# A change to a kernel

A Trainium2 kernel in raw Bass. Each change is traced through the code before it is run; then its result is given, and at the end why.

## The inputs

From the reference program:

~~~python
kernel_name = 'mk_gnn_resnorm_d4_gnn_r8_202e2d'
~~~

The reference program's inputs, by name, type and shape:

~~~text
x: float32 [256, 768]
src: int32 [4096]
dst: int32 [4096]
edge_type_3: int32 [4096]
L0_gnn_query_embs: float32 [8, 64, 768]
L0_gnn_W_rel1: float32 [3, 768, 768]
L0_gnn_W_root1: float32 [768, 768]
L0_gnn_b1: float32 [768]
L0_gnn_W_rel2: float32 [3, 768, 768]
L0_gnn_W_root2: float32 [768, 768]
L0_gnn_b2: float32 [768]
L0_gnn_Wg: float32 [768, 1536]
L0_gnn_bg: float32 [768]
L0_gnn_Wq: float32 [768, 1536]
L0_gnn_bq: float32 [768]
L1_gnn_W1: float32 [768, 768]
L1_gnn_b1: float32 [768]
L1_gnn_W2: float32 [768, 768]
L1_gnn_b2: float32 [768]
L2_gnn_W: float32 [768, 768]
L2_gnn_b: float32 [768]
L3_gnn_W1: float32 [3, 768, 768]
L3_gnn_q1: float32 [768, 4]
L3_gnn_k1: float32 [768, 4]
L3_gnn_b1: float32 [768]
L3_gnn_W2: float32 [3, 768, 768]
L3_gnn_q2: float32 [768, 1]
L3_gnn_k2: float32 [768, 1]
L3_gnn_b2: float32 [768]
~~~

## The kernel

This version passes the check below. Parts that the changes do not touch are left out, as marked.

~~~python
from contextlib import ExitStack
import concourse.bass as bass
from concourse import mybir
P = 128
N = 256
NM = N // P
F = 768
FC = F // P
FH = F // 2
E = 4096
EC = E // P
R = 3
B = 8
NB = N // B
L = 64
LH = 32
NJ = 4
JS = NB // NJ
STEPS = B * JS
HEADS = (4, 1)
BANKS = 8
RING_PRE = 3
RING_POST = 5
HOT = 4
ATT = 4
BIG = 1e30
EPS = 1e-5
EPS_Z = 1e-16
SLOPE = 0.2
ALU = mybir.AluOpType
ACT = mybir.ActivationFunctionType
AX = mybir.AxisListType
F32 = mybir.dt.float32
F32R = mybir.dt.float32r
F16 = mybir.dt.float16
BF16 = mybir.dt.bfloat16
I32 = mybir.dt.int32
WEIGHTS = (["WgT_q"] + [f"Wrel1_{r}" for r in range(R)] + ["Wroot1", "WgT_h", "WqT_h", "WqT_q"]
           + [f"Wrel2_{r}" for r in range(R)] + ["Wroot2", "WgT_h", "WqT_h", "WqT_q"]
           + ["gcn1", "gcn2"] + [f"W1T_{r}" for r in range(R)] + ["gcn3"] + [f"W2T_{r}" for r in range(R)]
           + [f"W1_{r}" for r in range(R)] + [f"W2_{r}" for r in range(R)])
PRE = 15
def weight_slot(i):
    return i % RING_PRE if i < PRE else (i - PRE) % RING_POST
def weight_before(i):
    for k in range(i - 1, -1, -1):
        if weight_slot(k) == weight_slot(i):
            return k
    return None
def weight_uses(i):
    return sum(weight_slot(k) == weight_slot(i) for k in range(i + 1))
def plan_tiles():
    t = [(("A", m, h), "AV"[h]) for m in range(NM) for h in range(2)]
    t += [(("qg", c, h), "V") for c in range(4) for h in range(2)]
    for g in range(2):
# ... lines 56 to 58 left out
        t += [(("Y", g, r, m, h), "AV"[h]) for r in range(R) for m in range(NM) for h in range(2)]
        t += [(("agg", g, c), "AV"[c % 2]) for c in range(FC)]
        t += [(("hg", g, m, h), "V") for m in range(NM) for h in range(2)]
        t += [(("alpha", g, c), "A") for c in range(FC)]
    t += [(("back", m, h), "V") for m in range(NM) for h in range(2)]
    t += [(("xT", 0, c), "AV"[c % 2]) for c in range(FC)]
    t += [(("Yg", 0, m, h), "AV"[h]) for m in range(NM) for h in range(2)]
    t += [(("agg", 2, c), "AV"[c % 2]) for c in range(FC)]
    t += [(("Yg", 1, m, h), "AV"[h]) for m in range(NM) for h in range(2)]
    t += [(("out", 0, m, h), "V") for m in range(NM) for h in range(2)]
    t += [(("wqk", 0), "A")]
    t += [(("xT", 1, c), "AV"[c % 2]) for c in range(FC)]
    t += [(("Yg", 2, m, h), "AV"[h]) for m in range(NM) for h in range(2)]
    t += [(("out", 1, m, h), "V") for m in range(NM) for h in range(2)]
    t += [(("wqk", 1), "A")]
    t += [(("xT", 2, c), "AV"[c % 2]) for c in range(FC)]
    for k in range(2):
        t += [(("QN", k), "A"), (("KT", k), "A")]
# ... lines 77 to 85 left out
TILES = plan_tiles()
NUMBER = {name: i for i, (name, _) in enumerate(TILES)}
DRAINS = {name: sum(e == TILES[i][1] for _, e in TILES[:i + 1]) for name, i in NUMBER.items()}
def build(nc, a, out):
    ctx = ExitStack()
    with ctx:
        def sem(name):
            return ctx.enter_context(nc.semaphore(name))
        def sb(name, shape, dt=F32, stack=ctx):
            return stack.enter_context(nc.sbuf_tensor(name, shape, dt))
        W = sb("weight_slots", [P, RING_PRE, FC, F])
        HA = sb("colsA", [P, FC, N])
        HB = sb("colsB", [P, FC, N])
        XT = sb("x_cols", [P, FC, N])
        QX = sb("qi_cols_or_x_rows", [P, NM * F])
        TY = sb("tanh_cols_or_y_rows", [P, NM * F])
        Y = sb("products", [P, NM, R, F])
        Acnt = sb("edge_counts", [P, NM, R, N])
        AnT = sb("mean_weights_T", [P, NM, R, N])
        AgT = sb("gcn_weights_T", [P, NM, N])
        ident = sb("ident", [P, P])
        sel = sb("gate_select", [P, JS, P], F32R)
        ones4 = sb("ones_per_node", [P, NJ])
        bcol = sb("bias_cols", [P, 5, FC])
        qk = [sb(f"qk{k}", [P, FC, 2 * HEADS[k]]) for k in range(2)]
        wqk = [sb(f"wqk{k}", [P, FC, R * 2 * HEADS[k]]) for k in range(2)]
        QN = sb("q_of_node", [P, NM, R * 2 * HEADS[0]])
        KT = sb("k_rows", [R * 2 * HEADS[0], N])
        idxf = sb("edge_floats", [P, 3, EC])
        comb = sb("edge_rel_src", [P, EC])
        cnt = sb("counts", [P, NM, 8])
# ... lines 117 to 120 left out
        early, late = ExitStack(), ExitStack()
        Mt = sb("gate_moving", [P, B, 2, F], F32R, early)
        qrep = sb("q_replicated", [P, 2, 2, F], F32, early)
        att = sb("gate_attention", [P, ATT, 2, F], F32, early)
        early.close()
        Wx = sb("weight_slots_late", [P, RING_POST - RING_PRE, FC, F], F32, late)
        U = sb("edge_scores", [P, NM, HEADS[0], R, N], F32, late)
        PT = sb("edge_weights_T", [P, NM, HEADS[0], R, N], F32, late)
        late.close()
        def flat(t):
            return t[:, :, :].rearrange("p c n -> p (c n)")
# ... lines 132 to 143 left out
        hg_hi = [Y[:, 0, m, :] for m in range(NM)]
        hg_lo = [Y[:, 1, m, :] for m in range(NM)]
        qiT = QX[:, :].rearrange("p (c n) -> p c n", c=FC)
# ... lines 147 to 149 left out
        yrows = TY[:, :].rearrange("p (m f) -> p m f", m=NM)
        brow = flat(XT).rearrange("p (m f) -> p m f", m=NM)
        xplus = [[Y[:, m, 2, :] for m in range(NM)]] * 2 + [
            [flat(HB)[:, m * F:(m + 1) * F] for m in range(NM)]]
        hide = AnT
        elu_m = U[:, 0, 0:2, :, :].rearrange("p h r n -> p (h r n)")
        Mt_graph = Mt[:, :, :, :].rearrange("p b h f -> p b (h f)")
        ps = ctx.enter_context(nc.psum_tensor("ps", [P, BANKS, 512], F32))
        gsum = [ps[:, 3 * i:3 * i + 3, :].rearrange("p b n -> p (b n)") for i in range(2)]
        gqi = [ps[:, 6 + i, 0:FC * NB].rearrange("p (c n) -> p c n", c=FC) for i in range(2)]
        def wslot(i):
            s = weight_slot(i)
            return W[:, s, :, :] if s < RING_PRE else Wx[:, s - RING_PRE, :, :]
        def psum(name, width, parts=P):
            return ps[0:parts, NUMBER[name] % BANKS, 0:width]
        tile_full = sem("tile_full")
        drained = {"A": sem("drained_by_act"), "V": sem("drained_by_dve")}
# ... lines 167 to 172 left out
        const_made = sem("const_made")
# ... lines 174 to 180 left out
        qg_hi_ready = sem("qg_hi_ready")
        qg_placed = sem("qg_placed")
        hg_hi_ready = sem("hg_hi_ready")
        hg_in = [sem(f"hg_in{b}") for b in range(B)]
        hg_placed = sem("hg_placed")
        qrep_in = [sem(f"qrep_in{u}") for u in range(2)]
        sum_ready = sem("sum_ready")
        sig_ready = sem("sig_ready")
        prod_ready = sem("prod_ready")
        prods_summed = sem("prods_summed")
        qi_copied = sem("qi_copied")
        tanh_ready = sem("tanh_ready")
        h_out = sem("h_out")
        dve_chain = sem("dve_chain")
# ... lines 195 to 207 left out
        def wait_drained(eng, *names):
            most = {}
            for name in names:
                e = TILES[NUMBER[name]][1]
                most[e] = max(most.get(e, 0), DRAINS[name])
            for e, n in most.items():
                eng.wait_ge(drained[e], n)
        def wait_full(eng, name):
            eng.wait_ge(tile_full, NUMBER[name] + 1)
        @block.sync
        def _(sp):
            for k, name in enumerate(("dst", "src", "etype")):
                sp.dma_start(idx[:, k, :], a[name].rearrange("(p c) -> p c", p=P)).then_inc(ints_in, 16)
            def load(i):
                before = weight_before(i)
                if before is not None:
                    sp.wait_ge(weights_used, before + 1)
                sp.dma_start(wslot(i), a[WEIGHTS[i]].rearrange("(c p) n -> p c n", p=P)).then_inc(
                    weight_in[weight_slot(i)], 16)
            qT_rows = a["qT"].rearrange("(c p) n -> p c n", p=P)
            for k in range(2):
                sp.dma_start(qT[k], qT_rows[:, 3 * k:3 * k + 3, :]).then_inc(q_in, 16)
            sp.dma_start(bg_row[:, :], a["bg"]).then_inc(small_in, 16)
            load(0)
            sp.dma_start(XT[:, :, :], a["xT"].rearrange("(c p) n -> p c n", p=P)).then_inc(x_in, 16)
            load(1)
            sp.dma_start(bcol[:, :, :], a["bias_cols"]).then_inc(small_in, 16)
            for k in range(2):
                sp.dma_start(qk[k][:, :, :], a[f"qk{k}"]).then_inc(small_in, 16)
            q_rows = a["q"].rearrange("(b h l) f -> b l h f", h=2, l=LH)
            def place_q(g, b, u):
                for n in range(NJ):
                    sp.dma_start(qrep[n * LH:(n + 1) * LH, u, :, :],
                                 q_rows[bass.ds(b, 1), :, :, :].rearrange("o l h f -> (o l) h f")).then_inc(
                        qrep_in[u], 16)
            for i in range(2, 9):
                load(i)
            for g in range(2):
                if g == 1:
                    for i in range(9, PRE + 1):
                        load(i)
                for u in range(2):
                    if g == 1:
                        sp.wait_ge(prod_ready, STEPS + JS * (u - 1))
                    place_q(g, u, u)
                with sp.Fori(1, B // 2) as i2:
                    for u in range(2):
                        sp.wait_ge(prod_ready, i2 * (2 * JS) + (STEPS * g + JS * (u - 1)))
                        place_q(g, i2 * 2 + u, u)
            for i in range(PRE + 1, len(WEIGHTS)):
                if i == PRE + RING_PRE:
                    sp.wait_ge(h_out, 2 * FC + 1)
                    for k in range(2):
                        sp.dma_start(brow[:, k, :], a[f"brow{k}"].partition_broadcast(P)).then_inc(brow_in, 16)
                load(i)
                if WEIGHTS[i] == "W2T_2":
                    sp.wait_ge(xplus_ready, 1)
                    sp.dma_start(brow[:, 0, :], a["brow2"].partition_broadcast(P)).then_inc(brow_in, 16)
            for m in range(NM):
                sp.wait_ge(x_ready, NM * 3 + m + 1)
                sp.dma_start(out[m * P:(m + 1) * P, :], xrows[:, m, :]).then_inc(out_done, 16)
            sp.wait_ge(out_done, 16 * NM)
        @block.gpsimd
        def _(pool):
            pool.iota(iota_i, [[1, F]], base=0, channel_multiplier=0).then_inc(iota_made, 1)
            pool.memset(ident[:, :], 0.0).then_inc(const_made, 1)
            pool.memset(ones4[:, :], 0.0).then_inc(const_made, 1)
            pool.wait_ge(const_made, 2)
            pool.affine_select(out=ident[:, :], in_=ident[:, :], compare_op=ALU.not_equal, fill=1.0, base=0,
                               pattern=[[-1, P]], channel_multiplier=1).then_inc(const_made, 1)
            for n in range(NJ):
                pool.wait_ge(const_made, 3 + n)
                pool.memset(ones4[n * LH:(n + 1) * LH, n:n + 1], 1.0).then_inc(const_made, 1)
            pool.wait_ge(const_made, 7)
            pool.memset(ones_row[:, :], 1.0).then_inc(const_made, 1)
            pool.wait_ge(const_made, 8)
            pool.memset(epsc[:, :], EPS).then_inc(const_made, 1)
            wait_drained(pool, ("qg", 3, 1))
            for part, rows in ((0, qg_hi), (1, qg_lo)):
                for b2 in range(2):
                    for h in range(2):
                        p0 = (2 * b2 + h) * LH
                        dst = Mt[part * LH:(part + 1) * LH, b2:B:2, h, :].bitcast(F32)
                        pool.dma_start(dst, rows[p0:p0 + LH, :, :]).then_inc(qg_placed, 16)
            pool.wait_ge(qg_placed, 16 * 8)
            pool.sem_inc(prods_summed, ATT)
            for g in range(2):
                for m in range(NM):
                    wait_drained(pool, ("hg", g, m, 1))
                    for q in range(B // NM):
                        b = m * (B // NM) + q
                        for part, rows in ((2, hg_hi), (3, hg_lo)):
                            for h in range(2):
                                pool.dma_start(Mt[part * LH:(part + 1) * LH, b, h, :].bitcast(F32),
                                               rows[m][q * NB:(q + 1) * NB, :]).then_inc(hg_in[b], 16)
                for b in range(B):
                    pool.wait_ge(hg_in[b], 64 * (g + 1))
                    pool.sem_inc(hg_placed, 1)
            for k in range(3):
                pool.wait_ge(x_ready, NM * (k + 1))
                pool.wait_ge(brow_in, 16 * (2 if k < 2 else 3))
                if k == 2:
                    wait_drained(pool, ("Yr", 0, R - 1, NM - 1, 1))
                for m in range(NM):
                    ins = pool.tensor_tensor(xplus[k][m], xrows[:, m, :], brow[:, k % 2, :], ALU.add)
                    if m == NM - 1:
                        ins.then_inc(xplus_ready, 1)
        @block.tensor
        def _(pe):
            weight = [0]
            def next_weight(name):
                i = weight[0]
                assert WEIGHTS[i] == name, (WEIGHTS[i], name)
                pe.wait_ge(weight_in[weight_slot(i)], 16 * weight_uses(i))
                weight[0] += 1
                return wslot(i)
            def acquire(name):
                i = NUMBER[name]
                if i >= BANKS:
                    wait_drained(pe, TILES[i - BANKS][0])
            def rows_half(name, cols, w, m, h, extra=None):
                acquire(name)
                if extra is not None:
                    pe.matmul(psum(name, FH), extra[0], extra[1], start=True, stop=False)
                for c in range(FC):
                    mm = pe.matmul(psum(name, FH), cols(c, m), w[:, c, h * FH:(h + 1) * FH],
                                   start=(c == 0 and extra is None), stop=(c == FC - 1))
                mm.then_inc(tile_full, 1)
                return mm
            def cols_chunk(name, c, pairs):
                acquire(name)
                for k, (w, x) in enumerate(pairs):
                    mm = pe.matmul(psum(name, N), w[:, c * P:(c + 1) * P], x,
                                   start=(k == 0), stop=(k == len(pairs) - 1))
                mm.then_inc(tile_full, 1)
            def used():
                pe.drain().then_inc(weights_used, 1)
            def of(t):
                return lambda c, m: t[:, c, m * P:(m + 1) * P]
            def edge_chunk(c, u, first, last):
                pe.wait_ge(hot_ready, c + 1)
                for m in range(NM):
                    for h in range(2):
                        mm = pe.matmul(psum(("A", m, h), FH), hot[u][:, F + m * P:F + (m + 1) * P],
                                       hot[u][:, h * FH:(h + 1) * FH], start=first, stop=last,
                                       skip_group_check=True)
                mm.then_inc(hot_used, 1)
                return mm
# ... lines 356 to 388 left out
            for g in range(2):
# ... lines 390 to 409 left out
                    for h in range(2):
                        rows_half(("hg", g, m, h), of(HA), w, m, h)
                used()
                def gate_sum(b, j, t, k):
                    if j == 0:
                        pe.wait_ge(hg_placed, b + (B * g + 1))
                    pe.wait_ge(sig_ready, t - 1)
                    for n in range(3):
                        mm = pe.matmul(gsum[k % 2][:, n * 512:(n + 1) * 512], sel[:, j, :],
                                       Mt_graph[:, bass.ds(b, 1), n * 512:(n + 1) * 512], start=True, stop=True)
                    mm.then_inc(sum_ready, 1)
                def gate_reduce(b, u, j, t, k):
                    if j == 0:
                        pe.wait_ge(qi_copied, b + B * g)
                    pe.wait_ge(prod_ready, t + 1)
                    for c in range(FC):
                        for h in range(2):
                            mm = pe.matmul(gqi[u][:, c, j * NJ:(j + 1) * NJ],
                                           att[:, k % ATT, h, c * P:(c + 1) * P], ones4[:, :],
                                           start=(h == 0), stop=(h == 1))
                    mm.then_inc(prods_summed, 1)
                def gate_pair(i2, last):
                    for k in range(2 * JS):
                        if not (last and k == 2 * JS - 1):
                            k1 = k + 1
                            gate_sum(i2 * 2 + k1 // JS, k1 % JS, i2 * (2 * JS) + (STEPS * g + k1), k1)
                        gate_reduce(i2 * 2 + k // JS, k // JS, k % JS, i2 * (2 * JS) + (STEPS * g + k), k)
                wait_drained(pe, ("hg", g, NM - 1, 1))
                pe.wait_ge(sel_made, 4)
                if g == 0:
                    pe.wait_ge(qg_placed, 16 * 8)
                pe.wait_ge(hg_placed, B * g + 1)
                for n in range(3):
                    mm = pe.matmul(gsum[0][:, n * 512:(n + 1) * 512], sel[:, 0, :],
                                   Mt_graph[:, 0, n * 512:(n + 1) * 512], start=True, stop=True)
                mm.then_inc(sum_ready, 1)
                with pe.Fori(0, B // 2 - 1) as i2:
                    gate_pair(i2, False)
                gate_pair(B // 2 - 1, True)
                wh = next_weight("WqT_h")
                wq = next_weight("WqT_q")
                pe.wait_ge(qi_copied, B * (g + 1) + 1)
                for c in range(FC):
                    cols_chunk(("alpha", g, c), c, [(wh[:, k, :], HA[:, k, :]) for k in range(FC)]
                               + [(wq[:, k, :], qiT[:, k, :]) for k in range(FC)])
# ... lines 455 to 464 left out
            def x_to_cols(k):
                pe.wait_ge(x_ready, NM * (k + 1))
                for c in range(FC):
                    acquire(("xT", k, c))
                    for m in range(NM):
                        mm = pe.transpose(psum(("xT", k, c), N)[:, m * P:(m + 1) * P],
                                          xrows[:, m, c * P:(c + 1) * P], ident[:, :])
                    mm.then_inc(tile_full, 1)
                wait_drained(pe, ("xT", k, FC - 1), ("xT", k, FC - 2))
            def gcn_product(k, name, x):
                w = next_weight(name)
                for m in range(NM):
                    for h in range(2):
                        rows_half(("Yg", k, m, h), of(x), w, m, h)
                used()
                wait_drained(pe, ("Yg", k, 1, 0), ("Yg", k, 1, 1))
            def gcn_rows(k, slot):
                for m in range(NM):
                    for h in range(2):
                        acquire(("out", k, m, h))
                        for s in range(NM):
                            mm = pe.matmul(psum(("out", k, m, h), FH), AgT[:, s, m * P:(m + 1) * P],
                                           Y[:, s, slot, h * FH:(h + 1) * FH], start=(s == 0), stop=(s == NM - 1))
                        mm.then_inc(tile_full, 1)
            def qk_weights(k):
                C = 2 * HEADS[k]
                acquire(("wqk", k))
                for r in range(R):
                    w = next_weight(f"W{k + 1}T_{r}")
                    for c in range(FC):
                        o = c * R * C + r * C
                        for f in range(FC):
                            mm = pe.matmul(psum(("wqk", k), 512)[:, o:o + C], w[:, f, c * P:(c + 1) * P],
                                           qk[k][:, f, :], start=(f == 0), stop=(f == FC - 1))
                    if r == R - 1:
                        mm.then_inc(tile_full, 1)
                    used()
            x_to_cols(0)
            gcn_product(0, "gcn1", HB)
            wait_drained(pe, ("AgT", 1))
            for c in range(FC):
                cols_chunk(("agg", 2, c), c, [(Y[:, s, 0, :], AgT[:, s, :]) for s in range(NM)])
            wait_drained(pe, ("agg", 2, FC - 1), ("agg", 2, FC - 2))
            gcn_product(1, "gcn2", HA)
            gcn_rows(0, 1)
            qk_weights(0)
            x_to_cols(1)
            gcn_product(2, "gcn3", HB)
            gcn_rows(1, 0)
            qk_weights(1)
            x_to_cols(2)
            for k in range(2):
                H, C = HEADS[k], 2 * HEADS[k]
                x = (HB, HA)[k]
                if k == 1:
                    pe.wait_ge(h_out, 2 * FC + 2)
                wait_drained(pe, ("wqk", k))
                acquire(("QN", k))
                for m in range(NM):
# ... lines 524 to 559 left out
                for m in range(NM):
                    for h in range(2):
                        name = ("att", m, h) if k == 0 else ("out", 2, m, h)
                        acquire(name)
                        D = F // H if k == 0 else FH
# ... lines 565 to 582 left out
        def _(act):
            def drain_copy(name, dst, src):
                wait_full(act, name)
                act.activation(dst, src, ACT.Copy).then_inc(drained["A"], 1)
# ... lines 587 to 595 left out
            for g in range(2):
# ... lines 597 to 609 left out
                for m in range(NM):
                    for h in range(2):
                        wait_full(act, ("hg", g, m, h))
                        act.activation(hg_hi[m][:, h * FH:(h + 1) * FH].bitcast(F32R), psum(("hg", g, m, h), FH),
                                       ACT.Copy).then_inc(hg_hi_ready, 1)
                with act.Fori(0, B // 2) as i2:
                    for k in range(2 * JS):
                        act.wait_ge(sum_ready, i2 * (2 * JS) + (STEPS * g + k + 1))
                        act.wait_ge(prods_summed, i2 * (2 * JS) + (STEPS * g + k + 1))
                        act.activation(att[:, k % ATT, :, :].rearrange("p h f -> p (h f)"), gsum[k % 2],
                                       ACT.Sigmoid).then_inc(sig_ready, 1)
                act.wait_ge(qi_copied, B * (g + 1) + 1)
                act.activation(TY[:, :], QX[:, :], ACT.Tanh).then_inc(tanh_ready, 1)
                for c in range(FC):
                    wait_full(act, ("alpha", g, c))
                    act.activation(alpha[:, c, :], psum(("alpha", g, c), N), ACT.Sigmoid,
                                   bias=bcol[:, 2, c:c + 1]).then_inc(drained["A"], 1)
            def layer_norm_std(k):
                for m in range(NM):
                    act.wait_ge(var_ready, NM * k + m + 1)
                    act.activation(mv[:, m, 2:3], mv[:, m, 1:2], ACT.Sqrt, bias=epsc[:, :]).then_inc(std_ready, 1)
            def drain_x(k):
                for c in range(0, FC, 2):
                    drain_copy(("xT", k, c), HB[:, c, :], psum(("xT", k, c), N))
            def drain_gcn(k, slot):
                for m in range(NM):
                    drain_copy(("Yg", k, m, 0), Y[:, m, slot, 0:FH], psum(("Yg", k, m, 0), FH))
            act.wait_ge(const_made, 9)
            layer_norm_std(0)
            drain_x(0)
# ... lines 640 to 643 left out
                               bias=bcol[:, 3, c:c + 1]).then_inc(drained["A"], 1)
            drain_gcn(1, 1)
            layer_norm_std(1)
            drain_copy(("wqk", 0), wqk[0][:, :, :].rearrange("p c n -> p (c n)"), psum(("wqk", 0), FC * R * 2 * HEADS[0]))
            drain_x(1)
            drain_gcn(2, 0)
            layer_norm_std(2)
            drain_copy(("wqk", 1), wqk[1][:, :, :].rearrange("p c n -> p (c n)"), psum(("wqk", 1), FC * R * 2 * HEADS[1]))
            drain_x(2)
            for k in range(2):
                H, C = HEADS[k], 2 * HEADS[k]
                drain_copy(("QN", k), QN[:, :, 0:R * C], psum(("QN", k), NM * R * C).rearrange("p (m c) -> p m c", m=NM))
                drain_copy(("KT", k), KT[0:R * C, :], psum(("KT", k), N, R * C))
                wait_drained(act, ("KT", k))
                for i in range((H * R + 1) // 2):
                    wait_full(act, ("Kb", k, i))
# ... lines 660 to 665 left out
                def exps(m):
                    act.wait_ge(nmax_ready, NM * k + m + 1)
                    for h in range(H):
                        v = U[:, m, h, :, :].rearrange("p r n -> p (r n)")
                        act.activation(v, v, ACT.Exp, bias=smx[:, m, 1, h:h + 1]).then_inc(e_ready, 1)
# ... lines 671 to 689 left out
        def _(dve):
            links = [0]
            def link(ins):
                links[0] += 1
                ins.then_inc(dve_chain, 1)
                dve.wait_ge(dve_chain, links[0])
            def drain_copy(name, dst, src):
                wait_full(dve, name)
                dve.tensor_copy(dst, src).then_inc(drained["V"], 1)
            dve.sem_inc(qi_copied, 1)
            dve.wait_ge(ints_in, 48)
            dve.wait_ge(iota_made, 1)
            dve.tensor_copy(iota_h, iota_i)
# ... lines 703 to 705 left out
            def one_hots(c, u, wait):
                if wait:
                    dve.wait_ge(hot_used, c - (HOT - 1))
                dve.tensor_scalar(hot[u][:, 0:F], iota_h, comb[:, bass.ds(c, 1)], None, ALU.is_equal)
                dve.tensor_scalar(hot[u][:, F:F + N], iota_h[:, 0:N], idxf[:, 0, bass.ds(c, 1)], None,
                                  ALU.is_equal).then_inc(hot_ready, 1)
# ... lines 712 to 754 left out
            for g in range(2):
# ... lines 756 to 774 left out
                        f = slice(h * FH, (h + 1) * FH)
                        dve.tensor_tensor(hg_lo[m][:, f].bitcast(F32R), psum(("hg", g, m, h), FH), hg_hi[m][:, f],
                                          ALU.subtract).then_inc(drained["V"], 1)
                def copy_qi(b, u, t):
                    dve.wait_ge(prods_summed, t + (ATT + 1))
                    dve.tensor_copy(qiT[:, :, bass.ds(b * NB, NB)], gqi[u]).then_inc(qi_copied, 1)
                def products(i2, first):
                    for k in range(2 * JS):
                        u = k // JS
                        if k % JS == 0:
                            dve.wait_ge(qrep_in[u], i2 * (16 * NJ) + 16 * NJ * (B // 2 * g + 1))
                        dve.wait_ge(sig_ready, i2 * (2 * JS) + (STEPS * g + k + 1))
                        v = att[:, k % ATT, :, :]
                        dve.tensor_tensor(v, v, qrep[:, u, :, :], ALU.mult).then_inc(prod_ready, 1)
                        if k % JS == 1 and not (first and u == 0):
                            copy_qi(i2 * 2 + (u - 1), 1 - u, i2 * (2 * JS) + (STEPS * g + JS * u - 1))
                products(0, True)
                with dve.Fori(1, B // 2) as i2:
                    products(i2, False)
                copy_qi(B - 1, 1, STEPS * (g + 1) - 1)
                dve.wait_ge(tanh_ready, g + 1)
                link(dve.tensor_tensor(thT, thT, HA[:, :, :], ALU.subtract))
                for c in range(FC):
                    wait_drained(dve, ("alpha", g, c))
                    link(dve.tensor_tensor(alpha[:, c, :], alpha[:, c, :], thT[:, c, :], ALU.mult))
                    dve.tensor_tensor(HB[:, c, :], alpha[:, c, :], HA[:, c, :], ALU.add).then_inc(h_out, 1)
            dve.wait_ge(h_out, 2 * FC)
            dve.tensor_tensor(HA[:, :, :], HB[:, :, :], XT[:, :, :], ALU.add).then_inc(h_out, 1)
            def layer_norm(k, source, drains):
                for m in range(NM):
# ... lines 805 to 822 left out
            def y_half(m, h):
                return yrows[:, m, h * FH:(h + 1) * FH]
            def drain_x(k):
                for c in range(1, FC, 2):
                    drain_copy(("xT", k, c), HB[:, c, :], psum(("xT", k, c), N))
            def drain_gcn(k, slot):
                for m in range(NM):
                    drain_copy(("Yg", k, m, 1), Y[:, m, slot, FH:F], psum(("Yg", k, m, 1), FH))
            def residual(k):
                dve.wait_ge(xplus_ready, k + 1)
                for m in range(NM):
                    for h in range(2):
                        wait_full(dve, ("out", k, m, h))
                        dve.tensor_tensor(y_half(m, h), psum(("out", k, m, h), FH), xplus[k][m][:, h * FH:(h + 1) * FH],
                                          ALU.add).then_inc(drained["V"], 1)
                wait_drained(dve, ("out", k, 1, 1))
# ... lines 839 to 854 left out
            for k in range(2):
                H, C = HEADS[k], 2 * HEADS[k]
# ... lines 857 to 880 left out
                if k == 0:
                    D = F // H
# ... lines 883 to 909 left out
def kernel(**inputs):
# ... lines 911 to 914 left out
    def cols(w):
        return np.ascontiguousarray(np.transpose(w))
    def chunks(v):
        return np.ascontiguousarray(np.swapaxes(v.reshape(FC, P, -1), 0, 1))
# ... lines 919 to 940 left out
    a = {k: nc.dram_tensor(f"in_{k}", x.shape, mb.dt.from_np(x.dtype), kind="ExternalInput").ap()
         for k, x in arrays.items()}
    out = nc.dram_tensor("out_x", (N, F), mb.dt.float32, kind="ExternalOutput").ap()
# ... lines 944 to 947 left out
~~~

## The check

Each version is built for the chip and then run in the instruction-level simulator with its race detector on. The run must end, and the outputs must be finite and agree with the reference within bounds. A version can fail by a data race, a semaphore race, a deadlock, NaN or inf, wrong values, a read of memory that it has not written, or a refusal by the build. The simulator fills memory that was never written with NaN and refuses most reads of bytes that still belong to an earlier tile. The race detector takes semaphore waits and drains, with what follows from them, as order. Queue order serves between TensorE's matmuls and transposes, except in the row-tile case below; on another engine it does not order a compute instruction's write after an earlier compute instruction's read, whatever the distance. It also counts as data races, when nothing orders them, two engines on one PSUM bank and 32-partition quadrant, reads included; two matmuls from different row tiles of one tiling mode into one bank and quadrant; and two Pool instructions in which different Q7 cores both read or both write the same 16 partitions, the cores being counted from each operand's start partition. A wait on an engine's compute instruction covers its earlier compute instructions. Most reads of SBUF or PSUM bytes last written under another tensor's name are refused, padding included.

## Change 1, to the kernel above

~~~diff
--- before.py
+++ after.py
@@ -23,6 +23,9 @@
 RING_POST = 5
 HOT = 4
 ATT = 4
+LAG = 3
+CHUNKS = (slice(0, 512), slice(512, 2 * F))
+REDS = STEPS + LAG
 BIG = 1e30
 EPS = 1e-5
 EPS_Z = 1e-16
@@ -35,11 +38,15 @@
 F16 = mybir.dt.float16
 BF16 = mybir.dt.bfloat16
 I32 = mybir.dt.int32
-WEIGHTS = (["WgT_q"] + [f"Wrel1_{r}" for r in range(R)] + ["Wroot1", "WgT_h", "WqT_h", "WqT_q"]
-           + [f"Wrel2_{r}" for r in range(R)] + ["Wroot2", "WgT_h", "WqT_h", "WqT_q"]
-           + ["gcn1", "gcn2"] + [f"W1T_{r}" for r in range(R)] + ["gcn3"] + [f"W2T_{r}" for r in range(R)]
-           + [f"W1_{r}" for r in range(R)] + [f"W2_{r}" for r in range(R)])
-PRE = 15
+WEIGHTS = ["WgT_q"]
+GATE_AT = []
+for _g in range(2):
+    WEIGHTS += [f"Wrel{_g + 1}_{_r}" for _r in range(R)] + [f"Wroot{_g + 1}", "WgT_h"]
+    WEIGHTS += [f"W{_g + 1}T_{_r}" for _r in range(R)]
+    GATE_AT.append(len(WEIGHTS))
+    WEIGHTS += ["WqT_h", "WqT_q"]
+PRE = len(WEIGHTS)
+WEIGHTS += ["gcn1", "gcn2", "gcn3"] + [f"W1_{_r}" for _r in range(R)] + [f"W2_{_r}" for _r in range(R)]
 def weight_slot(i):
     return i % RING_PRE if i < PRE else (i - PRE) % RING_POST
 def weight_before(i):
@@ -59,6 +66,8 @@
         t += [(("Y", g, r, m, h), "AV"[h]) for r in range(R) for m in range(NM) for h in range(2)]
         t += [(("agg", g, c), "AV"[c % 2]) for c in range(FC)]
         t += [(("hg", g, m, h), "V") for m in range(NM) for h in range(2)]
+        t += [(("wqk", g), "A")]
+        t += [(("qiT", g, c), "AV"[c % 2]) for c in range(FC)]
         t += [(("alpha", g, c), "A") for c in range(FC)]
     t += [(("back", m, h), "V") for m in range(NM) for h in range(2)]
     t += [(("xT", 0, c), "AV"[c % 2]) for c in range(FC)]
@@ -66,11 +75,9 @@
     t += [(("agg", 2, c), "AV"[c % 2]) for c in range(FC)]
     t += [(("Yg", 1, m, h), "AV"[h]) for m in range(NM) for h in range(2)]
     t += [(("out", 0, m, h), "V") for m in range(NM) for h in range(2)]
-    t += [(("wqk", 0), "A")]
     t += [(("xT", 1, c), "AV"[c % 2]) for c in range(FC)]
     t += [(("Yg", 2, m, h), "AV"[h]) for m in range(NM) for h in range(2)]
     t += [(("out", 1, m, h), "V") for m in range(NM) for h in range(2)]
-    t += [(("wqk", 1), "A")]
     t += [(("xT", 2, c), "AV"[c % 2]) for c in range(FC)]
     for k in range(2):
         t += [(("QN", k), "A"), (("KT", k), "A")]
@@ -105,12 +112,12 @@
         AgT = sb("gcn_weights_T", [P, NM, N])
         ident = sb("ident", [P, P])
         sel = sb("gate_select", [P, JS, P], F32R)
-        ones4 = sb("ones_per_node", [P, NJ])
+        window = sb("ones_window", [P, 2 * P])
         bcol = sb("bias_cols", [P, 5, FC])
         qk = [sb(f"qk{k}", [P, FC, 2 * HEADS[k]]) for k in range(2)]
         wqk = [sb(f"wqk{k}", [P, FC, R * 2 * HEADS[k]]) for k in range(2)]
         QN = sb("q_of_node", [P, NM, R * 2 * HEADS[0]])
-        KT = sb("k_rows", [R * 2 * HEADS[0], N])
+        KT = window[0:R * 2 * HEADS[0], :]
         idxf = sb("edge_floats", [P, 3, EC])
         comb = sb("edge_rel_src", [P, EC])
         cnt = sb("counts", [P, NM, 8])
@@ -121,7 +128,7 @@
         early, late = ExitStack(), ExitStack()
         Mt = sb("gate_moving", [P, B, 2, F], F32R, early)
         qrep = sb("q_replicated", [P, 2, 2, F], F32, early)
-        att = sb("gate_attention", [P, ATT, 2, F], F32, early)
+        att = sb("gate_products", [P, ATT, 2, F], F32, early)
         early.close()
         Wx = sb("weight_slots_late", [P, RING_POST - RING_PRE, FC, F], F32, late)
         U = sb("edge_scores", [P, NM, HEADS[0], R, N], F32, late)
@@ -153,10 +160,12 @@
             [flat(HB)[:, m * F:(m + 1) * F] for m in range(NM)]]
         hide = AnT
         elu_m = U[:, 0, 0:2, :, :].rearrange("p h r n -> p (h r n)")
+        att_flat = [att[:, i, :, :].rearrange("p h f -> p (h f)") for i in range(ATT)]
+        qrep_flat = [qrep[:, u, :, :].rearrange("p h f -> p (h f)") for u in range(2)]
         Mt_graph = Mt[:, :, :, :].rearrange("p b h f -> p b (h f)")
         ps = ctx.enter_context(nc.psum_tensor("ps", [P, BANKS, 512], F32))
         gsum = [ps[:, 3 * i:3 * i + 3, :].rearrange("p b n -> p (b n)") for i in range(2)]
-        gqi = [ps[:, 6 + i, 0:FC * NB].rearrange("p (c n) -> p c n", c=FC) for i in range(2)]
+        gqi = [ps[:, 6 + h, 0:FH] for h in range(2)]
         def wslot(i):
             s = weight_slot(i)
             return W[:, s, :, :] if s < RING_PRE else Wx[:, s - RING_PRE, :, :]
@@ -181,14 +190,15 @@
         qg_hi_ready = sem("qg_hi_ready")
         qg_placed = sem("qg_placed")
         hg_hi_ready = sem("hg_hi_ready")
-        hg_in = [sem(f"hg_in{b}") for b in range(B)]
+        hg_in = [[sem(f"hg_{part}_in{b}") for b in range(B)] for part in ("hi", "lo")]
         hg_placed = sem("hg_placed")
         qrep_in = [sem(f"qrep_in{u}") for u in range(2)]
         sum_ready = sem("sum_ready")
         sig_ready = sem("sig_ready")
         prod_ready = sem("prod_ready")
+        halves_added = sem("halves_added")
         prods_summed = sem("prods_summed")
-        qi_copied = sem("qi_copied")
+        qi_rows = sem("qi_rows")
         tanh_ready = sem("tanh_ready")
         h_out = sem("h_out")
         dve_chain = sem("dve_chain")
@@ -214,6 +224,12 @@
                 eng.wait_ge(drained[e], n)
         def wait_full(eng, name):
             eng.wait_ge(tile_full, NUMBER[name] + 1)
+        def place_hg(queue, m, part):
+            rows = (hg_hi, hg_lo)[part][m]
+            for q in range(B // NM):
+                b = m * (B // NM) + q
+                queue.dma_start(Mt[(2 + part) * LH:(3 + part) * LH, b, :, :].bitcast(F32),
+                                rows[q * NB:(q + 1) * NB, :].unsqueeze(1).broadcast_to([NB, 2, F])).then_inc(hg_in[part][b], 16)
         @block.sync
         def _(sp):
             for k, name in enumerate(("dst", "src", "etype")):
@@ -240,27 +256,32 @@
                     sp.dma_start(qrep[n * LH:(n + 1) * LH, u, :, :],
                                  q_rows[bass.ds(b, 1), :, :, :].rearrange("o l h f -> (o l) h f")).then_inc(
                         qrep_in[u], 16)
-            for i in range(2, 9):
-                load(i)
+            at = 2
             for g in range(2):
-                if g == 1:
-                    for i in range(9, PRE + 1):
-                        load(i)
                 for u in range(2):
                     if g == 1:
-                        sp.wait_ge(prod_ready, STEPS + JS * (u - 1))
+                        sp.wait_ge(prod_ready, 4 + 2 * (STEPS + JS * (u - 1)))
                     place_q(g, u, u)
+                while at < GATE_AT[g]:
+                    load(at)
+                    at += 1
+                for m in range(NM):
+                    wait_drained(sp, ("hg", g, m, 1))
+                    place_hg(sp, m, 0)
+                while weight_before(at) < GATE_AT[g]:
+                    load(at)
+                    at += 1
                 with sp.Fori(1, B // 2) as i2:
                     for u in range(2):
-                        sp.wait_ge(prod_ready, i2 * (2 * JS) + (STEPS * g + JS * (u - 1)))
+                        sp.wait_ge(prod_ready, i2 * (4 * JS) + (4 + 2 * (STEPS * g + JS * (u - 1))))
                         place_q(g, i2 * 2 + u, u)
-            for i in range(PRE + 1, len(WEIGHTS)):
+            for i in range(at, len(WEIGHTS)):
                 if i == PRE + RING_PRE:
                     sp.wait_ge(h_out, 2 * FC + 1)
                     for k in range(2):
                         sp.dma_start(brow[:, k, :], a[f"brow{k}"].partition_broadcast(P)).then_inc(brow_in, 16)
                 load(i)
-                if WEIGHTS[i] == "W2T_2":
+                if WEIGHTS[i] == "W1_0":
                     sp.wait_ge(xplus_ready, 1)
                     sp.dma_start(brow[:, 0, :], a["brow2"].partition_broadcast(P)).then_inc(brow_in, 16)
             for m in range(NM):
@@ -271,13 +292,13 @@
         def _(pool):
             pool.iota(iota_i, [[1, F]], base=0, channel_multiplier=0).then_inc(iota_made, 1)
             pool.memset(ident[:, :], 0.0).then_inc(const_made, 1)
-            pool.memset(ones4[:, :], 0.0).then_inc(const_made, 1)
+            pool.memset(window[:, :], 0.0).then_inc(const_made, 1)
             pool.wait_ge(const_made, 2)
             pool.affine_select(out=ident[:, :], in_=ident[:, :], compare_op=ALU.not_equal, fill=1.0, base=0,
                                pattern=[[-1, P]], channel_multiplier=1).then_inc(const_made, 1)
             for n in range(NJ):
                 pool.wait_ge(const_made, 3 + n)
-                pool.memset(ones4[n * LH:(n + 1) * LH, n:n + 1], 1.0).then_inc(const_made, 1)
+                pool.memset(window[n * LH:(n + 1) * LH, P - NJ + n:P - NJ + n + 1], 1.0).then_inc(const_made, 1)
             pool.wait_ge(const_made, 7)
             pool.memset(ones_row[:, :], 1.0).then_inc(const_made, 1)
             pool.wait_ge(const_made, 8)
@@ -289,20 +310,20 @@
                         p0 = (2 * b2 + h) * LH
                         dst = Mt[part * LH:(part + 1) * LH, b2:B:2, h, :].bitcast(F32)
                         pool.dma_start(dst, rows[p0:p0 + LH, :, :]).then_inc(qg_placed, 16)
-            pool.wait_ge(qg_placed, 16 * 8)
-            pool.sem_inc(prods_summed, ATT)
+            pool.sem_inc(halves_added, LAG)
             for g in range(2):
                 for m in range(NM):
                     wait_drained(pool, ("hg", g, m, 1))
-                    for q in range(B // NM):
-                        b = m * (B // NM) + q
-                        for part, rows in ((2, hg_hi), (3, hg_lo)):
-                            for h in range(2):
-                                pool.dma_start(Mt[part * LH:(part + 1) * LH, b, h, :].bitcast(F32),
-                                               rows[m][q * NB:(q + 1) * NB, :]).then_inc(hg_in[b], 16)
+                    place_hg(pool, m, 1)
                 for b in range(B):
-                    pool.wait_ge(hg_in[b], 64 * (g + 1))
+                    for part in range(2):
+                        pool.wait_ge(hg_in[part][b], 16 * (g + 1))
                     pool.sem_inc(hg_placed, 1)
+                with pool.Fori(0, STEPS // ATT) as i:
+                    for k in range(ATT):
+                        pool.wait_ge(prod_ready, i * (2 * ATT) + (4 + 2 * (STEPS * g + k + 1)))
+                        pool.tensor_tensor(att[:, k, 0, :], att[:, k, 0, :], att[:, k, 1, :], ALU.add).then_inc(
+                            halves_added, 1)
             for k in range(3):
                 pool.wait_ge(x_ready, NM * (k + 1))
                 pool.wait_ge(brow_in, 16 * (2 if k < 2 else 3))
@@ -344,6 +365,19 @@
                 pe.drain().then_inc(weights_used, 1)
             def of(t):
                 return lambda c, m: t[:, c, m * P:(m + 1) * P]
+            def qk_weights(k):
+                C = 2 * HEADS[k]
+                acquire(("wqk", k))
+                for r in range(R):
+                    w = next_weight(f"W{k + 1}T_{r}")
+                    for c in range(FC):
+                        o = c * R * C + r * C
+                        for f in range(FC):
+                            mm = pe.matmul(psum(("wqk", k), 512)[:, o:o + C], w[:, f, c * P:(c + 1) * P],
+                                           qk[k][:, f, :], start=(f == 0), stop=(f == FC - 1))
+                    if r == R - 1:
+                        mm.then_inc(tile_full, 1)
+                    used()
             def edge_chunk(c, u, first, last):
                 pe.wait_ge(hot_ready, c + 1)
                 for m in range(NM):
@@ -410,45 +444,47 @@
                     for h in range(2):
                         rows_half(("hg", g, m, h), of(HA), w, m, h)
                 used()
-                def gate_sum(b, j, t, k):
-                    if j == 0:
-                        pe.wait_ge(hg_placed, b + (B * g + 1))
-                    pe.wait_ge(sig_ready, t - 1)
+                qk_weights(g)
+                def gate_sum(i, k):
+                    if k % JS == 0:
+                        pe.wait_ge(hg_placed, i * (B // NM) + (B * g + k // JS + 1))
                     for n in range(3):
-                        mm = pe.matmul(gsum[k % 2][:, n * 512:(n + 1) * 512], sel[:, j, :],
-                                       Mt_graph[:, bass.ds(b, 1), n * 512:(n + 1) * 512], start=True, stop=True)
-                    mm.then_inc(sum_ready, 1)
-                def gate_reduce(b, u, j, t, k):
-                    if j == 0:
-                        pe.wait_ge(qi_copied, b + B * g)
-                    pe.wait_ge(prod_ready, t + 1)
-                    for c in range(FC):
-                        for h in range(2):
-                            mm = pe.matmul(gqi[u][:, c, j * NJ:(j + 1) * NJ],
-                                           att[:, k % ATT, h, c * P:(c + 1) * P], ones4[:, :],
-                                           start=(h == 0), stop=(h == 1))
+                        if n < 2:
+                            pe.wait_ge(prod_ready, i * STEPS + (2 * (STEPS * g + k) + 1 + n))
+                        mm = pe.matmul(gsum[k % 2][:, n * 512:(n + 1) * 512], sel[:, k % JS, :],
+                                       Mt_graph[:, bass.ds(i * (B // NM) + k // JS, 1), n * 512:(n + 1) * 512],
+                                       start=True, stop=True)
+                        if n != 1:
+                            mm.then_inc(sum_ready, 1)
+                def gate_reduce(k, added):
+                    pe.wait_ge(halves_added, added)
+                    z = P - NJ - k * NJ
+                    for h in range(2):
+                        mm = pe.matmul(gqi[h], window[:, z:z + P], att[:, k % ATT, 0, h * FH:(h + 1) * FH],
+                                       start=(k == 0), stop=(k == STEPS // NM - 1), skip_group_check=True)
                     mm.then_inc(prods_summed, 1)
-                def gate_pair(i2, last):
-                    for k in range(2 * JS):
-                        if not (last and k == 2 * JS - 1):
-                            k1 = k + 1
-                            gate_sum(i2 * 2 + k1 // JS, k1 % JS, i2 * (2 * JS) + (STEPS * g + k1), k1)
-                        gate_reduce(i2 * 2 + k // JS, k // JS, k % JS, i2 * (2 * JS) + (STEPS * g + k), k)
-                wait_drained(pe, ("hg", g, NM - 1, 1))
+                wait_drained(pe, ("hg", g, NM - 1, 1), ("wqk", g))
                 pe.wait_ge(sel_made, 4)
                 if g == 0:
                     pe.wait_ge(qg_placed, 16 * 8)
-                pe.wait_ge(hg_placed, B * g + 1)
-                for n in range(3):
-                    mm = pe.matmul(gsum[0][:, n * 512:(n + 1) * 512], sel[:, 0, :],
-                                   Mt_graph[:, 0, n * 512:(n + 1) * 512], start=True, stop=True)
-                mm.then_inc(sum_ready, 1)
-                with pe.Fori(0, B // 2 - 1) as i2:
-                    gate_pair(i2, False)
-                gate_pair(B // 2 - 1, True)
+                with pe.Fori(0, NM) as i:
+                    for k in range(STEPS // NM):
+                        gate_sum(i, k)
+                        if k == LAG:
+                            pe.wait_ge(qi_rows, i + NM * g)
+                        gate_reduce((k - LAG) % (STEPS // NM), i * (STEPS // NM) + (STEPS * g + k + 1))
+                for k in range(STEPS // NM - LAG, STEPS // NM):
+                    gate_reduce(k, STEPS * g + STEPS // NM + k + 1 + LAG)
+                pe.wait_ge(qi_rows, NM * (g + 1))
+                for c in range(FC):
+                    acquire(("qiT", g, c))
+                    for m in range(NM):
+                        mm = pe.transpose(psum(("qiT", g, c), N)[:, m * P:(m + 1) * P],
+                                          yrows[:, m, c * P:(c + 1) * P], ident[:, :])
+                    mm.then_inc(tile_full, 1)
                 wh = next_weight("WqT_h")
                 wq = next_weight("WqT_q")
-                pe.wait_ge(qi_copied, B * (g + 1) + 1)
+                wait_drained(pe, ("qiT", g, FC - 2), ("qiT", g, FC - 1))
                 for c in range(FC):
                     cols_chunk(("alpha", g, c), c, [(wh[:, k, :], HA[:, k, :]) for k in range(FC)]
                                + [(wq[:, k, :], qiT[:, k, :]) for k in range(FC)])
@@ -486,19 +522,6 @@
                             mm = pe.matmul(psum(("out", k, m, h), FH), AgT[:, s, m * P:(m + 1) * P],
                                            Y[:, s, slot, h * FH:(h + 1) * FH], start=(s == 0), stop=(s == NM - 1))
                         mm.then_inc(tile_full, 1)
-            def qk_weights(k):
-                C = 2 * HEADS[k]
-                acquire(("wqk", k))
-                for r in range(R):
-                    w = next_weight(f"W{k + 1}T_{r}")
-                    for c in range(FC):
-                        o = c * R * C + r * C
-                        for f in range(FC):
-                            mm = pe.matmul(psum(("wqk", k), 512)[:, o:o + C], w[:, f, c * P:(c + 1) * P],
-                                           qk[k][:, f, :], start=(f == 0), stop=(f == FC - 1))
-                    if r == R - 1:
-                        mm.then_inc(tile_full, 1)
-                    used()
             x_to_cols(0)
             gcn_product(0, "gcn1", HB)
             wait_drained(pe, ("AgT", 1))
@@ -507,11 +530,9 @@
             wait_drained(pe, ("agg", 2, FC - 1), ("agg", 2, FC - 2))
             gcn_product(1, "gcn2", HA)
             gcn_rows(0, 1)
-            qk_weights(0)
             x_to_cols(1)
             gcn_product(2, "gcn3", HB)
             gcn_rows(1, 0)
-            qk_weights(1)
             x_to_cols(2)
             for k in range(2):
                 H, C = HEADS[k], 2 * HEADS[k]
@@ -612,13 +633,28 @@
                         wait_full(act, ("hg", g, m, h))
                         act.activation(hg_hi[m][:, h * FH:(h + 1) * FH].bitcast(F32R), psum(("hg", g, m, h), FH),
                                        ACT.Copy).then_inc(hg_hi_ready, 1)
-                with act.Fori(0, B // 2) as i2:
-                    for k in range(2 * JS):
-                        act.wait_ge(sum_ready, i2 * (2 * JS) + (STEPS * g + k + 1))
-                        act.wait_ge(prods_summed, i2 * (2 * JS) + (STEPS * g + k + 1))
-                        act.activation(att[:, k % ATT, :, :].rearrange("p h f -> p (h f)"), gsum[k % 2],
-                                       ACT.Sigmoid).then_inc(sig_ready, 1)
-                act.wait_ge(qi_copied, B * (g + 1) + 1)
+                drain_copy(("wqk", g), wqk[g][:, :, :].rearrange("p c n -> p (c n)"),
+                           psum(("wqk", g), FC * R * 2 * HEADS[g]))
+                def sigmoids(first, end):
+                    with act.Fori(first // 2, end // 2) as i:
+                        for k in range(2):
+                            for n in range(2):
+                                act.wait_ge(sum_ready, i * 4 + (2 * STEPS * g + 2 * k + n + 1))
+                                v = gsum[k][:, CHUNKS[n]]
+                                act.activation(v, v, ACT.Sigmoid).then_inc(sig_ready, 1)
+                def drain_qi(m):
+                    act.wait_ge(prods_summed, REDS * g + LAG + STEPS // NM * (m + 1))
+                    for h in range(2):
+                        ins = act.activation(yrows[:, m, h * FH:(h + 1) * FH], gqi[h], ACT.Copy)
+                    ins.then_inc(qi_rows, 1)
+                half = STEPS // NM + LAG + 1
+                sigmoids(0, half)
+                drain_qi(0)
+                sigmoids(half, STEPS)
+                drain_qi(1)
+                for c in range(0, FC, 2):
+                    drain_copy(("qiT", g, c), qiT[:, c, :], psum(("qiT", g, c), N))
+                wait_drained(act, ("qiT", g, FC - 2), ("qiT", g, FC - 1))
                 act.activation(TY[:, :], QX[:, :], ACT.Tanh).then_inc(tanh_ready, 1)
                 for c in range(FC):
                     wait_full(act, ("alpha", g, c))
@@ -644,11 +680,9 @@
                                bias=bcol[:, 3, c:c + 1]).then_inc(drained["A"], 1)
             drain_gcn(1, 1)
             layer_norm_std(1)
-            drain_copy(("wqk", 0), wqk[0][:, :, :].rearrange("p c n -> p (c n)"), psum(("wqk", 0), FC * R * 2 * HEADS[0]))
             drain_x(1)
             drain_gcn(2, 0)
             layer_norm_std(2)
-            drain_copy(("wqk", 1), wqk[1][:, :, :].rearrange("p c n -> p (c n)"), psum(("wqk", 1), FC * R * 2 * HEADS[1]))
             drain_x(2)
             for k in range(2):
                 H, C = HEADS[k], 2 * HEADS[k]
@@ -696,7 +730,7 @@
             def drain_copy(name, dst, src):
                 wait_full(dve, name)
                 dve.tensor_copy(dst, src).then_inc(drained["V"], 1)
-            dve.sem_inc(qi_copied, 1)
+            dve.sem_inc(prod_ready, 4)
             dve.wait_ge(ints_in, 48)
             dve.wait_ge(iota_made, 1)
             dve.tensor_copy(iota_h, iota_i)
@@ -775,23 +809,18 @@
                         f = slice(h * FH, (h + 1) * FH)
                         dve.tensor_tensor(hg_lo[m][:, f].bitcast(F32R), psum(("hg", g, m, h), FH), hg_hi[m][:, f],
                                           ALU.subtract).then_inc(drained["V"], 1)
-                def copy_qi(b, u, t):
-                    dve.wait_ge(prods_summed, t + (ATT + 1))
-                    dve.tensor_copy(qiT[:, :, bass.ds(b * NB, NB)], gqi[u]).then_inc(qi_copied, 1)
-                def products(i2, first):
+                with dve.Fori(0, B // 2) as i2:
                     for k in range(2 * JS):
                         u = k // JS
                         if k % JS == 0:
                             dve.wait_ge(qrep_in[u], i2 * (16 * NJ) + 16 * NJ * (B // 2 * g + 1))
-                        dve.wait_ge(sig_ready, i2 * (2 * JS) + (STEPS * g + k + 1))
-                        v = att[:, k % ATT, :, :]
-                        dve.tensor_tensor(v, v, qrep[:, u, :, :], ALU.mult).then_inc(prod_ready, 1)
-                        if k % JS == 1 and not (first and u == 0):
-                            copy_qi(i2 * 2 + (u - 1), 1 - u, i2 * (2 * JS) + (STEPS * g + JS * u - 1))
-                products(0, True)
-                with dve.Fori(1, B // 2) as i2:
-                    products(i2, False)
-                copy_qi(B - 1, 1, STEPS * (g + 1) - 1)
+                        dve.wait_ge(prods_summed, i2 * (2 * JS) + (REDS * g + k))
+                        for n in range(2):
+                            dve.wait_ge(sig_ready, i2 * (4 * JS) + (2 * (STEPS * g + k) + n + 1))
+                            dve.tensor_tensor(att_flat[k % ATT][:, CHUNKS[n]], gsum[k % 2][:, CHUNKS[n]],
+                                              qrep_flat[u][:, CHUNKS[n]], ALU.mult).then_inc(prod_ready, 1)
+                for c in range(1, FC, 2):
+                    drain_copy(("qiT", g, c), qiT[:, c, :], psum(("qiT", g, c), N))
                 dve.wait_ge(tanh_ready, g + 1)
                 link(dve.tensor_tensor(thT, thT, HA[:, :, :], ALU.subtract))
                 for c in range(FC):
~~~

### Trace

1. The diff, hunk by hunk.
- Constants: LAG=3, CHUNKS (0:512, 512:1536), REDS=67 (NB=32, JS=8, STEPS=64).
- WEIGHTS is reordered so that W1T and W2T come before each gate; GATE_AT=[9,19], PRE=21.
- Tiles: wqk and qiT are added per g, the late wqk tiles removed.
- `window` [P,256] replaces ones4, and KT becomes a view of it.
- gqi becomes banks 6 and 7, [P,384] each.
- Semaphores: hg_in is split into hi/lo, halves_added and qi_rows are new, qi_copied is gone.
- SP: place_q moves earlier, and hg hi placement and the load loops change.
- Pool: window memsets, hg lo placement, half adds.
- PE: qk_weights moves; new gate_sum, gate_reduce and transposes.
- ACT: sigmoid in place in PSUM, drain_qi.
- DVE: products come from PSUM in chunks, plus qiT drains.

2. Space. ones4 (16 B) and KT (1024 B) go and window (1024 B) comes, so the total falls. KT is written by ACT only after `wait_full(("KT",k))`, a PE increment later than every gate matmul, so window's readers are finished.

3. Window contents. Ones sit at column 124+n for partition group n. With z = 124-4k, they land in output column 4k+n. For k=0, z=124 and the slice is 124:252; for k=31, z=0. That is row 4k+n within the 128 nodes of m. Pool's memsets keep the const_made counts 2, 3..7.

4. Can gate_sum overwrite gsum too early? Step t waits prod_ready 2t+1, then 2t+2. The semaphore starts at 4 and gains 2 per step, so step t-2 chunk 0 gives 4+2(t-2)+1 = 2t+1, and chunk 1 gives 2t+2. Steps 0 and 1 pass on the initial 4. Per trip i, `i * STEPS` is 64 = 32 steps × 2. At g=1 t=64 the wait is 129, right after step 62 chunk 0. Matmul n=2 follows n=1's wait, which covers banks 1 and 2.

5. sum_ready rises at n=0 and n=2. ACT waits 4i+128g+2k+n+1: 1, 2, 3, 4 in the first trip. Chunk 0 is exactly one bank and chunk 1 two, so PE, ACT and DVE work on distinct banks. ACT writes fp32 to PSUM, which is legal; DVE takes one PSUM input and one SBUF input. DVE's sig_ready wait 2(64g+16i2+k)+n+1 matches.

6. The att ring. Call s of gate_reduce handles step s-3 and waits halves_added s+1. Initial 3 plus the s-2 additions gives s+1. Tail calls k=29..31 wait 64g+65..67, and 3+62..64 agrees. DVE at step t waits REDS*g+t; step t-4 is reduced by call t-1, giving t. Calls per g: 64+3=67=REDS. Pool's wait 4+2(64g+4i+k+1) covers both chunks.

7. What do the first three calls at g=0 read? They are `gate_reduce(29..31)`, slots 1, 2, 3, before any product is written to these slots. Would that be unwritten memory? The declarations of qg_hi and qg_lo are left out. The old code held ACT's first att write behind `qg_placed` 128 through `sem_inc(prods_summed, ATT)`. `rows[p0:p0+LH, :, :]` fills four batches of F, so each of qg_hi and qg_lo is 12288 B, together exactly att's 24576 B. The printed lines thus point to att holding those rows, finite and under its own name. PE waits `qg_placed` 16*8 first, so the reads would be ordered. The sums go to banks 6 and 7 and k=0 restarts them with start=True. At g=1 the slots hold old products. This is strongly suggested, though not printed.

8. The removed Pool wait on qg_placed: att's first DVE write needs sig_ready, which needs sum_ready, and PE had waited qg_placed. The DMA reads are therefore finished. Later Pool adds follow prod_ready.

9. gqi. Before call k=0 of trip i=1, PE waits qi_rows 1. ACT's sigmoids(0,36) need gate_sum(35), issued at k=3 before that wait. gate_sum(35) needs products of step 33, which need prods_summed 33, reached by call 32. drain_qi(0) needs 35, reached by call 34. No cycle. At i=0, g=1 the wait is 2, also met. The dummy calls at a gate's start follow the drains of hg and wqk, whose A and V counts cover every earlier tile.

10. Transposes. PE waits qi_rows 2(g+1); halves_added 67 already implies that all product reads of gsum are finished. ACT drains even qiT and DVE odd ones, as in TILES, with order hg, wqk, qiT, alpha on each engine. Tanh overwrites TY after waiting on DVE's qiT 5 drain, which itself waited for the last transpose. PE waits both drains before alpha.

11. Weights. SP g=0 loads 2..8, then 9, 10, 11 (before=8, wait 9, met by the third W1T use, ahead of the gate). g=1 loads 12..18, then 19, 20, 21 (slot 0 before=18). From 22 on, i=24 is the first Wx slot and follows h_out 13. W1_0 is 24, so brow2 follows xplus_ready 1 and needs none of PE's later work. Gcn weights 21..23 were loaded earlier. No deadlock.

12. qk0 and qk1 are now read earlier. PE's small_in wait is left out. bg_row shares that semaphore with bcol and the two qk loads, and a sound wait for bg_row must be the full 64, since the Trainium skill warns that two DMAs in flight sharing a semaphore make intermediate values meaningless. Likely closed.

13. hg placement. SP waits the V drain of ("hg",g,m,1), and DVE subtracts hg_hi there; its wait on hg_hi_ready falls in omitted lines. The destination [32,2,768] at partitions 64 and 96 matches the old parts. Pool waits both hi and lo semaphores at 16(g+1) before hg_placed. A broadcast source is allowed; the destination names each element once.

14. place_q at g=0 is no longer behind load(8) (weights_used 6). Does setup data live in qrep? qT, hot and iota placements are left out. qT as two pieces of 6144 B fits QX and TY as well as qrep. No printed line shows an alias, so no race can be claimed. At g=1 the waits 116 and 132 equal 4+2·56 and 4+2·64, which release each buffer correctly.

15. Weighing. All printed counts agree for first, middle and last trips. The riskiest new access is the lagged dummy read of att slots 1..3 at g=0, closed by PE's `qg_placed` wait if att holds the qg rows, as the sizes indicate. The early qrep load is a second, unseen risk. The forecast is a pass.

Verdict before the run: it passes the check (chance of passing: 74 in 100).

### Result

The version passed the check.

## Why change 1 passed

A near version deadlocked:

~~~text
DeadlockException: Deadlock detected!
simulate(): machine quiescent with 7 timeline(s) still parked — deadlock:
  Core 0: PE waits for ACT, ACT waits for PE.
  The program has branches, so an instruction said to be still to come may never run.
  Core 0: PE is stuck at I-979 (RegisterAlu, just before kernel.py:463): qi_rows (Sem148) is 0 and must be >= 1. ACT I-3291 (Activation, kernel.py:648) would add 1, but comes 10 instructions after I-3274, where ACT is stuck; 3 more instructions would add to it.
[cut]
~~~

From that version to this one:

~~~diff
--- before.py
+++ after.py
@@ -648,5 +648,5 @@
                         ins = act.activation(yrows[:, m, h * FH:(h + 1) * FH], gqi[h], ACT.Copy)
                     ins.then_inc(qi_rows, 1)
-                half = STEPS // NM + 2 * LAG
+                half = STEPS // NM + LAG + 1
                 sigmoids(0, half)
                 drain_qi(0)
~~~

The tightest place is ACT's switch from sigmoids to draining the first half's sums. PE accumulates nodes 0 to 127 in banks 6 and 7. In trip i=1 it must wait `qi_rows` at k == LAG, before call k=0 restarts those banks. `gate_sum(i, k)` stands above that wait, so PE has issued steps 0 to 35 (32+3), but not step 36.

`half = STEPS // NM + LAG + 1` is 36, so `sigmoids(0, half)` handles steps 0 to 35. `drain_qi(0)` then needs `prods_summed` 3+32 = 35. PE's 35th reduce, at i=1, k=2, supplies it ahead of the wait.

With `2 * LAG`, half is 38, and ACT wants the sums of steps 36 and 37 before it drains. PE issues step 36 only after `qi_rows` reaches 1, and only ACT adds to it. The message shows this ring: `qi_rows (Sem148) is 0 and must be >= 1`, with ACT I-3291 the increment and I-3274 the instruction where ACT is stuck. I-3274 is likely the step 36 sigmoid waiting on `sum_ready`, since the message does not name that semaphore.

The deciding rule comes from the code: each engine takes its stream in order, so the sigmoids ahead of the drain may need only sums that PE issues ahead of its wait.

The trace in hindsight. The forecast was right. Step 9 decided it: `sigmoids(0,36)` needs nothing later than `gate_sum(35)`, issued before the `qi_rows` wait, and the drain needs `prods_summed` 35 from call 34. The near version's deadlock confirms that this was the tight place. Steps 7, 12, 13 and 14 rested on left-out lines: where the qg rows lie, PE's `small_in` wait, DVE's `hg_hi_ready` wait, and what shares memory with `qrep`. The pass settles these for the checker: no refused read, NaN or race. It does not print the missing lines and shows nothing about a chip.

To carry over. When a software-pipelined loop is split so that one engine drains an accumulator midway, count the last step the producer issues before its wait for that drain, and check that the consumer asks for no later step before it drains.
